# A change to a kernel

A Trainium2 kernel in raw Bass for eight cores. Each change is traced through the code before it is run; then its result is given, and at the end why.

## The inputs

From the reference program:

~~~python
kernel_name = 'mk_seq_preln_d2_jaxref_1024_3ebe4b'
~~~

The reference program's inputs, by name, type and shape, before any split over the cores:

~~~text
L0_attn_x: float32 [8, 2048, 1024]
L0_attn_norm_scale: float32 [1024]
L0_attn_w_in: float32 [1024, 4256]
L0_attn_conv_weight: float32 [4, 2048]
L0_attn_conv_bias: float32 [2048]
L0_attn_A_log: float32 [32]
L0_attn_dt_bias: float32 [32]
L0_attn_w_out: float32 [2048, 1024]
L0_ffn_W1: float32 [4096, 1024]
L0_ffn_b1: float32 [4096]
L0_ffn_W2: float32 [1024, 4096]
L0_ffn_b2: float32 [1024]
L1_attn_Wq: float32 [1024, 1024]
L1_attn_Wk: float32 [1024, 1024]
L1_attn_Wv: float32 [1024, 1024]
L1_attn_Wg: float32 [1024, 1024]
L1_attn_bg: float32 [1024]
L1_attn_Wo: float32 [1024, 1024]
L1_ffn_w_gate: int32 [3072, 1024]
L1_ffn_w_up: int32 [3072, 1024]
L1_ffn_w_down: int32 [1024, 3072]
~~~

## The kernel

This version passes the check below. Parts that the changes do not touch are left out, as marked.

~~~python
from contextlib import ExitStack
import numpy as np
import concourse.bass as bass
import concourse.mybir as mybir
from concourse.bass_utils import run_bass_kernel_spmd
from concourse.alu_op_type import AluOpType as ALU
F32 = mybir.dt.float32
BF16 = mybir.dt.bfloat16
I32 = mybir.dt.int32
AF = mybir.ActivationFunctionType
AX = mybir.AxisListType
D = 1024
T = 2048
DI = 2048
NH = 32
KC = 8
TILE = 512
PHASES = "ABCD"
class Scope:
    def __init__(self, nc, main, prefix):
        self.nc, self.main, self.prefix = nc, main, prefix
        self.stack = ExitStack()
    def sb(self, name, shape, dtype):
        return self.stack.enter_context(self.nc.sbuf_tensor(self.prefix + name, shape, dtype))
    def ps(self, name, shape, dtype):
        return self.stack.enter_context(self.nc.psum_tensor(self.prefix + name, shape, dtype))
    def sems(self, names):
        return {n: self.main.enter_context(self.nc.semaphore(self.prefix + n)) for n in names.split()}
    def close(self):
        self.stack.close()
def phase_A(nc, main, G):
    ntiles = T // TILE
    NQ = 4
    NG = 6
    NS = 8
    NU = 50
    P = Scope(nc, main, "pA_")
    xr, sid, sidb = G["xr"], G["sid"], G["sidb"]
# ... lines 39 to 46 left out
    late = ext("A_late", [128, TILE])
    lrow = ext("A_lrow", [8, TILE])
# ... lines 49 to 55 stand in the diff
    sbm = [P.sb(f"sbm{i}", [128, TILE + 4], BF16) for i in range(4)]
    halo = P.sb("halo", [128, 64], BF16)
# ... lines 58 to 64 stand in the diff
    stateb = [P.sb(f"stateb{i}", [128, DI], BF16) for i in range(2)]
    ring = [P.sb(f"ring{i}", [128, 1024], BF16) for i in range(NS)]
# ... lines 67 to 91 left out
    U = Scope(nc, main, "pAu_")
# ... lines 93 to 95 left out
    U = Scope(nc, main, "pAv_")
    xq = [U.sb(f"xq{i}", [128, TILE], BF16) for i in range(4)]
    t1 = [U.sb(f"t1_{i}", [128, TILE], F32) for i in range(2)]
    rms, var = t1
    U.close()
    eps = G["eps"]
    onesD = G["onesD"]
    U = Scope(nc, main, "pAp_")
    bank = [U.ps(f"bank{i}", [128, 512], F32) for i in range(8)]
    U.close()
    U = Scope(nc, main, "pAq_")
    bankb = [U.ps(f"bankb{i}", [128, 1024], BF16) for i in range(8)]
    U.close()
    stat = bank[6:8]
    expb = (bank[0], bank[5])
    gate_first = (3, 4, 5, 0, 2, 3)
    S = P.sems("d_ini d_late d_x0 d_x0b d_x1 d_x2 d_x3 d_c0 d_c1 d_c2 d_c3 d_c4 d_c5 d_w0 d_w1 d_w2 d_w3 d_w4 d_w5 d_w6 d_w7 "
               "d_L v_sel v_ini a_eA v_eA a_xq p_st a_ln v_ln v_xn g_res "
               "p_pj a_pj a_cx v_cv a_cv a_dt v_dt p_ms v_ms a_bt p_gt a_gt p_hT v_X v_X2 p_sU v_st a_sb g_dec "
               "d_s0 d_s1 a_ws p_E a_E v_M p_y a_y g_CE v_yg p_w p_o v_o")
    G["ring"] = [S["d_w%d" % k] for k in range(NS)], 16 * NU * ntiles // NS
    def load_piece(e, k):
        if k >= 2:
            e.wait_ge(S["a_ws"], k - 1)
        e.dma_start(ws[k % 2][:], G["B_piece"](k)).then_inc(S["d_s%d" % (k % 2)], 16)
    AFTER_SCAN = {38: 10, 40: 11, 44: 12, 46: 13, 48: 14, 49: 15}
    def x_tile(i, c):
        return xr[:, c * T + i * TILE:c * T + (i + 1) * TILE]
    CASTS = (0, 2, 6, 10, 18, 34)
    def nth_E(m):
# ... lines 126 to 133 stand in the diff
            return S["p_pj"], 18 * i + u + 1
        if u < 34:
            return S["p_gt"], 16 * i + u - 17
# ... lines 137 to 139 left out
    def sp(e):
        xv = xr[:].rearrange("p (c t) -> p c t", c=KC)
        xi = G["x_in"].rearrange("(c p) t -> p c t", p=128)
        e.dma_start(xv[:, 0:4, 0:TILE], xi[:, 0:4, 0:TILE]).then_inc(S["d_x0"], 16)
        e.dma_start(xv[:, 4:8, 0:TILE], xi[:, 4:8, 0:TILE]).then_inc(S["d_x0b"], 16)
        for i in range(ntiles):
            for u in range(NU):
# ... lines 147 to 169 left out
                if n >= NS:
                    e.wait_ge(*unit_used(n - NS))
                e.dma_start(ring[n % NS][:], wt[u]).then_inc(S["d_w%d" % (n % NS)], 16)
    def norm_sums(e, i, j):
# ... lines 174 to 180 stand in the diff
        if i > 0:
            e.wait_ge(S["g_res"], 24 * i)
            e.wait_ge(S["v_xn"], 16 * i)
        e.activation(mean[:], stat[0][:, 0:TILE], AF.Copy).then_inc(S["a_ln"], 1)
        e.wait_ge(S["a_ln"], b + 1)
        e.activation(rms[:], mean[:], AF.Square).then_inc(S["a_ln"], 1)
        e.wait_ge(S["v_ln"], 4 * i + 1)
        e.activation(rstd[:], var[:], AF.Ln, bias=eps[:, 0:1]).then_inc(S["a_ln"], 1)
        e.wait_ge(S["a_ln"], b + 3)
        e.activation(rstd[:], rstd[:], AF.Exp, scale=-0.5).then_inc(S["a_ln"], 1)
        e.wait_ge(S["v_ln"], 4 * i + 3)
# ... lines 192 to 197 stand in the diff
                     accum_out=G["acc"][:, k:k + 1]).then_inc(S["a_ws"], 1)
    def conv_silu(e, i, c):
# ... lines 200 to 204 left out
    def gate_silu(e, i, j):
        n = 16 * i + j
        r = gate_first[j] if j < NG else (j - NG) % 6
        e.wait_ge(S["p_gt"], n + 1)
        if n >= NG:
            e.wait_ge(S["v_yg"], n - NG + 1)
        e.activation(sg[n % NG][:], bank[r][:, 0:TILE], AF.Silu).then_inc(S["a_gt"], 1)
    def exp_L(e, i, p):
# ... lines 213 to 216 left out
        e.activation(eb[n % 2][:], expb[nth_eL(p) % 2][:, 0:TILE], AF.Exp, scale=-1.0).then_inc(S["a_E"], 1)
    def y_out(e, i, b):
        q, k = divmod(b, 4)
        e.wait_ge(S["p_y"], 32 * i + 2 * b + 2)
        dst = hb[:].rearrange("p (j t) -> p j t", j=16)[:, 4 * k:4 * k + 4, q * 128:(q + 1) * 128]
        e.activation(dst, bank[2 + b % 2][:, 0:TILE].rearrange("p (j t) -> p j t", j=4),
                     AF.Copy).then_inc(S["a_y"], 1)
    def state_cast(e, i, q):
        n = 4 * i + q
        e.wait_ge(S["v_st"], 2 * n + 2)
        if n >= 1:
            e.wait_ge(S["p_y"], 8 * n)
        dst = stateb[(n + 1) % 2][:].rearrange("p (j f c) -> p j f c", j=16, f=2)
# ... lines 230 to 233 left out
    def act(e):
# ... lines 235 to 250 left out
        for i in range(ntiles):
# ... lines 252 to 267 left out
            for c in range(16):
# ... lines 269 to 276 left out
                e.activation(cvt[n % 2][:], src[:, 0:TILE], AF.Identity, scale=scw[:, 4 * c + 3:4 * c + 4],
                             bias=scb[:, c:c + 1]).then_inc(S["a_pj"], 1)
                if c == 1:
# ... lines 280 to 283 left out
                    e.activation(Lst[0:32, :], R2[:], AF.Copy, scale=-1.0).then_inc(S["a_dt"], 1)
                    e.activation(R1[:], R2[:], AF.Exp).then_inc(S["a_dt"], 1)
                if c == 2:
                    e.wait_ge(S["v_dt"], 10 * i + 9)
                    e.activation(R3[:], R3[:], AF.Exp).then_inc(S["a_dt"], 1)
# ... lines 289 to 294 left out
            e.activation(BT[:], bankb[2][:, 0:256], AF.Copy).then_inc(S["a_bt"], 1)
            for j in range(NG):
# ... lines 297 to 299 left out
            for m in range(32):
# ... lines 301 to 303 left out
                e.activation(Ef[m % 4][:], expb[nth_E(m) % 2][:, 0:TILE], AF.Exp).then_inc(S["a_E"], 1)
# ... lines 305 to 309 left out
                    state_cast(e, i, m // 8)
                if m % 3 == 0 and m > 0:
# ... lines 312 to 327 stand in the diff
        e.wait_ge(S["a_ln"], 6 * i + 2)
        e.tensor_tensor(var[:], stat[1][:, 0:TILE], rms[:], ALU.subtract).then_inc(S["v_ln"], 1)
        e.wait_ge(S["a_ln"], 6 * i + 4)
        e.tensor_tensor(rms[:], rstd[:], rstd[:], ALU.mult).then_inc(S["v_ln"], 1)
        e.wait_ge(S["v_ln"], b + 2)
        e.tensor_tensor(var[:], rms[:], var[:], ALU.mult).then_inc(S["v_ln"], 1)
        e.wait_ge(S["a_ln"], 6 * i + 6)
        e.tensor_tensor(stat[1][:, 0:TILE], rstd[:], var[:], ALU.mult).then_inc(S["v_ln"], 1)
        if i > 0:
            e.wait_ge(S["p_gt"], 16 * i)
    def norm_chunk(e, i, c):
        n = 16 * i + 2 * c
        e.tensor_tensor(t1[c % 2][:], x_tile(i, c), stat[0][:, 0:TILE], ALU.subtract).then_inc(S["v_xn"], 1)
        if c == 0:
            e.wait_ge(S["v_ln"], 4 * i + 4)
# ... lines 343 to 353 stand in the diff
        e.wait_ge(S["a_dt"], 7 * i + 2)
        e.tensor_scalar(R0[:], R0[:], sdtb[:, 0:1], 0.0, ALU.add, ALU.max).then_inc(S["v_dt"], 1)
        e.wait_ge(S["a_dt"], 7 * i + 4)
        e.wait_ge(S["v_dt"], b + 1)
        e.tensor_tensor(R0[:], R0[:], R1[:], ALU.add).then_inc(S["v_dt"], 1)
        e.wait_ge(S["v_dt"], b + 2)
        e.tensor_scalar(R1[:], R0[:], negA[:, 0:1], None, ALU.mult, ALU.bypass).then_inc(S["v_dt"], 1)
        e.wait_ge(S["v_dt"], b + 3)
        for q in range(NQ):
            e.tensor_tensor_scan(R2[:, q * 128:(q + 1) * 128], ones32[:], R1[:, q * 128:(q + 1) * 128],
                                 zero32[:, 0:1], ALU.mult, ALU.add).then_inc(S["v_dt"], 1)
    def dt_second(e, i):
        e.wait_ge(S["a_dt"], 7 * i + 5)
        e.wait_ge(S["v_dt"], 10 * i + 7)
        e.scalar_tensor_tensor(Lst[32:64, :], R2[:], -1.0, Lst[0:32, :], ALU.mult,
                               ALU.subtract).then_inc(S["v_dt"], 1)
        L4 = R2[:].rearrange("p (q t) -> p q t", q=NQ)
        e.tensor_tensor(R3[:].rearrange("p (q t) -> p q t", q=NQ), L4[:, :, 127:128].broadcast_to([NH, NQ, 128]),
                        L4, ALU.subtract).then_inc(S["v_dt"], 1)
        e.wait_ge(S["a_dt"], 7 * i + 6)
        e4 = R1[:].rearrange("p (q t) -> p q t", q=NQ)
        e.tensor_tensor(eLd[:].rearrange("p (q j) -> p q j", q=NQ), bcast(spick[:], [NH, NQ, 16], 1),
                        e4[:, :, 127:128].broadcast_to([NH, NQ, 16]), ALU.mult).then_inc(S["v_dt"], 1)
# ... lines 377 to 407 left out
    def dve(e):
# ... lines 409 to 429 left out
        for i in range(ntiles):
# ... lines 431 to 446 left out
            for m in range(32):
# ... lines 448 to 452 left out
                e.tensor_tensor(Mb[m % 4][:].rearrange("p (h t) -> p h t", h=4),
                                Ef[m % 4][:].rearrange("p (h t) -> p h t", h=4),
                                bcast(bank[1][:, q * 128:(q + 1) * 128], [128, 4, 128], 1),
                                ALU.mult).then_inc(S["v_M"], 1)
                if g == 1:
                    e.wait_ge(S["p_sU"], n + 1)
                    e.wait_ge(S["g_dec"], n + 1)
                    for b in range(2):
                        e.tensor_tensor(state[:, 512 * b:512 * b + 512], state[:, 512 * b:512 * b + 512],
                                        bank[6 + b][:, 0:512], ALU.add).then_inc(S["v_st"], 1)
# ... lines 463 to 467 left out
            for j in range(16):
                e.wait_ge(S["a_gt"], 16 * i + j + 1)
                hj = hb[:, j * TILE:(j + 1) * TILE]
                e.tensor_tensor(hj, hj, sg[(16 * i + j) % NG][:], ALU.mult).then_inc(S["v_yg"], 1)
            if i + 1 < ntiles:
                norm_dve(e, i + 1)
                for c in range(KC):
# ... lines 475 to 481 stand in the diff
        e.wait_ge(S["d_x0b"], 16)
        e.dma_start(wt[2:6], W[2:6]).then_inc(S["d_c1"], 16)
# ... lines 484 to 487 left out
        for i in range(ntiles):
            for c in range(KC):
                b = 24 * i + 3 * c
                tmp = ptmp[c % 2]
                if c == 0:
                    e.wait_ge(S["a_ln"], 6 * i + 4)
                e.tensor_tensor(tmp[:], x_tile(i, c), mean[:], ALU.subtract).then_inc(S["g_res"], 1)
                e.wait_ge(S["g_res"], b + 1)
                e.tensor_tensor(tmp[:], tmp[:], rstd[:], ALU.mult).then_inc(S["g_res"], 1)
                e.wait_ge(S["g_res"], b + 2)
                e.wait_ge(S["v_xn"], 16 * i + 2 * c + 1)
                e.tensor_tensor(x_tile(i, c), x_tile(i, c), tmp[:], ALU.add).then_inc(S["g_res"], 1)
# ... lines 500 to 504 left out
            for pc in range(16):
# ... lines 506 to 508 left out
                if pc % 4 == 2:
                    e.wait_ge(S["v_ms"], 2 * i + 1)
                    if n >= 1:
                        e.wait_ge(S["v_st"], 2 * n)
# ... lines 513 to 523 left out
    def norm_pe(e, i, j):
        e.wait_ge(S["a_xq"], 16 * i + j + 1)
        e.matmul(stat[j % 2][:, 0:TILE], onesD[:], xq[(16 * i + j) % 4][:], start=(j < 2),
                 stop=(j >= 14)).then_inc(S["p_st"], 1)
# ... lines 528 to 562 left out
    def pe(e):
# ... lines 564 to 567 left out
        for i in range(ntiles):
# ... lines 569 to 610 left out
            for m in range(32):
# ... lines 612 to 635 left out
                for k in range(2):
                    j = 2 * g + k
                    col = ((m % 2) * 2 + k) * 128
                    dst = bank[2 + (m // 2) % 2][:, col:col + 128]
# ... lines 640 to 644 left out
                    op = e.matmul(dst, stateb[n % 2][:, j * 128:(j + 1) * 128],
# ... lines 646 to 654 left out
            for j in range(NG, 16):
                r = j - NG
# ... lines 657 to 662 left out
                elif r == 4:
                    e.wait_ge(S["v_X2"], 8 * (i + 1))
# ... lines 665 to 682 stand in the diff
                    for f in range(8):
# ... lines 684 to 703 stand in the diff
        if half == 0 and i > 0:
            e.wait_ge(S["v_xn"], 16 * i)
        for c in range(KC):
            e.wait_ge(S["a_xq"], 16 * i + 2 * c + half + 1)
            op = e.matmul(L["stat"][half][:, 0:TILE], L["onesD"][:],
                          L["xq"][:, (2 * c + half) * TILE:(2 * c + half + 1) * TILE],
                          start=(c == 0), stop=(c == KC - 1))
        op.then_inc(S["p_st"], 1)
def norm_act(e, S, i, L):
    e.wait_ge(S["p_st"], 2 * i + 1)
    if i > 0:
        e.wait_ge(S["v_var"], i)
    e.activation(L["m2"][:], L["stat"][0][:, 0:TILE], AF.Square).then_inc(S["a_m2"], 1)
    e.wait_ge(S["v_var"], i + 1)
    if i > 0:
        e.wait_ge(S["v_xn"], 16 * i)
# ... lines 720 to 733 stand in the diff
            e.wait_ge(S["a_rs"], 2 * i + 2)
            if free is not None:
                e.wait_ge(*free)
        e.wait_ge(S["v_xn"], n + 1)
        e.tensor_tensor(xn[:, c * TILE:(c + 1) * TILE], L["t1"][c % 2][:], L["rstd"][:],
                        ALU.mult).then_inc(S["v_xn"], 1)
def phase_B(nc, main, G, before):
    ntiles = T // TILE
    FF = 4096
    NFC = FF // 128
    NS = 8
    NW = 6
    LEAD = 6
    P = Scope(nc, main, "pB_")
    xr = G["xr"]
# ... lines 749 to 756 stand in the diff
    wsg = [P.sb(f"wsg{i}", [128, 1024], BF16) for i in range(3)]
    tot = P.sb("tot", [128, 2], F32)
# ... lines 759 to 763 left out
    L["stat"] = [P.ps(f"stat{i}", [128, 512], F32) for i in range(2)]
    S = P.sems("d_ini d_s0 d_s1 d_s2 d_s3 d_s4 d_s5 d_t0 d_t1 d_t2 d_t3 d_t4 d_t5 d_t6 d_t7 "
               "v_ini v_sc p_sc a_sg v_tn a_xq p_st a_m2 v_var a_rs v_xn p_h a_h p_o v_o")
    d_w, w0 = G["ring"]
    def place(r):
        return ("up", "down")[r // 8 % 2], r // 16, r % 8
    def piece(m):
        kind, h, k = place(m // 2)
        unit = 8 * h + k if kind == "up" else 16 + 2 * k + h
        return G["B_piece"](2 * unit + m % 2)
# ... lines 774 to 782 left out
    def load_unit(e, n):
        e.wait_ge(*unit_used(n - NS))
        e.wait_ge(S["d_t%d" % (n % NS)], 64)
        e.dma_start(ring[n % NS][:], wt[n % 32]).then_inc(d_w[n % NS], 16)
    def store_unit(e, n):
        e.wait_ge(S["v_tn"], 2 * n + 2)
        e.dma_start(wt[n], ring[n % NS][:]).then_inc(S["d_t%d" % (n % NS)], 16)
    def bank_free(e, g):
        if g >= 6:
# ... lines 792 to 794 left out
            else:
                e.wait_ge(S["v_o"], 16 * b + r - 32 + 1)
    def sp(e):
# ... lines 798 to 811 left out
    def signs(e, n):
        for m in (2 * n, 2 * n + 1):
            e.wait_ge(S["d_s%d" % (m % NW)], 16 * (m // NW + 1))
# ... lines 815 to 829 stand in the diff
            signs(e, n)
        for p in range(2):
            for r in range(32):
# ... lines 833 to 835 left out
                if kind == "up":
                    for g in range(4 * k, 4 * k + 4):
                        fc = 16 * h + g // 2
                        e.wait_ge(S["p_h"], 64 * p + 32 * h + g + 1)
# ... lines 840 to 847 stand in the diff
        for w in range(5):
            e.wait_ge(S["p_h"], (66, 74, 82, 98, 106)[w])
            G["cast_C"](e, w)
    def ternary(e, n):
        if n >= NS:
            e.wait_ge(*unit_used(n - NS))
            e.wait_ge(S["d_t%d" % (n % NS)], 16 * (n // NS))
        for m in (2 * n, 2 * n + 1):
            e.wait_ge(S["a_sg"], m + 1)
            e.scalar_tensor_tensor(ring[n % NS][:, (m % 2) * 1024:(m % 2 + 1) * 1024], ws[m % NW][:], bound(m),
                                   wsg[m % 3][:], ALU.is_gt, ALU.min).then_inc(S["v_tn"], 1)
    def add_down(e, p, r):
# ... lines 860 to 862 left out
        for a in range(2):
            i = 2 * p + a
            g = 2 * k + a
            xc = xr[:, k * T + i * TILE:k * T + (i + 1) * TILE]
            src = pkm[(96 * p + 48 * h + 32 + g) % 6][:, 0:TILE]
            e.wait_ge(S["p_o"], 32 * p + 16 * h + g + 1)
            if h == 0:
                e.scalar_tensor_tensor(xc, src, sb2[:, k:k + 1], xc, ALU.add, ALU.add).then_inc(S["v_o"], 1)
            else:
                e.tensor_tensor(xc, xc, src, ALU.add).then_inc(S["v_o"], 1)
    def dve(e):
# ... lines 874 to 876 left out
        e.reduce_sum(tot[:], G["acc"][:].rearrange("p (w m) -> p w m", w=2), axis=AX.X).then_inc(S["v_sc"], 1)
        e.wait_ge(S["p_sc"], 1)
        e.tensor_scalar(thr[:], pkm[0][:, 0:2], 1.0 / (FF * D), 1e-8, ALU.mult, ALU.max).then_inc(S["v_sc"], 1)
# ... lines 880 to 887 stand in the diff
        for p in range(2):
            for r in range(32):
                if r >= 2:
                    add_down(e, p, r - 2)
# ... lines 892 to 899 stand in the diff
        if n < 32:
            e.wait_ge(S["v_tn"], 2 * n + 2)
        else:
            e.wait_ge(d_w[n % NS], w0 + 16 * (n // NS - 3))
    def pe(e):
        for sem, v in before:
            e.wait_ge(sem, v)
# ... lines 907 to 914 stand in the diff
                kind, h, k = place(r)
                n = 32 * p + r
                base = 96 * p + 48 * h
                unit_there(e, n)
# ... lines 919 to 926 stand in the diff
                                          ring[n % NS][:, b * 1024 + c * 128:b * 1024 + (c + 1) * 128],
                                          xn[a][:, c * TILE:(c + 1) * TILE], start=(c == 0), stop=(c == KC - 1))
                        op.then_inc(S["p_h"], 1)
                else:
                    for a in range(2):
                        g = 32 + 2 * k + a
                        bank_free(e, base + g)
                        for f in range(16):
                            if k == 0:
                                e.wait_ge(S["a_h"], 64 * p + 32 * h + 2 * f + a + 1)
                            op = e.matmul(pkm[(base + g) % 6][:, 0:TILE], ring[n % NS][:, f * 128:(f + 1) * 128],
                                          hb[:, (2 * f + a) * TILE:(2 * f + a + 1) * TILE],
# ... lines 939 to 948 stand in the diff
    xr, onesD, eps = G["xr"], G["onesD"], G["eps"]
    W = G["cws"]
    cast = G["S_cast"]
    bgT = nc.dram_tensor("C_bgT", [128, KC], F32, kind="ExternalInput").ap()
    xn = P.sb("xn", [128, KC * T], BF16)
    Wv = P.sb("Wv", [128, KC * D], BF16)
    Wq = P.sb("Wq", [128, KC * D], BF16)
    Wg = P.sb("Wg", [128, KC * D], BF16)
    KVb = P.sb("KVb", [128, D], BF16)
    KS = P.sb("KS", [128, D], BF16)
    mean = P.sb("mean", [128, TILE], F32)
    var = P.sb("var", [128, TILE], F32)
    rstd = P.sb("rstd", [128, TILE], F32)
    t1 = [P.sb(f"t1_{i}", [128, TILE], F32) for i in range(2)]
    et = [P.sb(f"et{i}", [128, TILE], F32) for i in range(3)]
    xq = [P.sb(f"xq{i}", [128, TILE], BF16) for i in range(8)]
    sbg = P.sb("sbg", [128, KC], F32)
    U = Scope(nc, main, "pCu_")
    Wk = U.sb("Wk", [128, KC * D], BF16)
    U.close()
    Z = Scope(nc, main, "pCv_")
    zs = Z.sb("zs", [128, KC * TILE], F32)
    U = Scope(nc, main, "pCw_")
    kt = U.sb("kt", [128, 4 * D], BF16)
    vA = U.sb("vA", [128, 4 * 8 * 130], BF16)
    U.close()
    U = Scope(nc, main, "pCx_")
    qb = U.sb("qb", [128, KC * TILE], BF16)
    gT = U.sb("gT", [128, KC * TILE], BF16)
    U.close()
    Z.close()
    bank = [P.ps(f"bank{i}", [128, 512], F32) for i in range(8)]
    kvb, stat, rb = bank[0:3], bank[3:5], bank[5:8]
    S = P.sems("d_bg d_k0 d_k1 d_v0 d_v1 d_q d_g d_o v_ini a_xq p_st a_ln v_ln v_xn "
               "p_kv v_k1 a_k v_k a_v p_acc a_kv p_q v_q1 a_q v_q p_den v_den a_z p_g a_g v_zg p_num v_o2 p_w v_w")
# ... lines 984 to 990 stand in the diff
        o = (fc // 4) * 4096 + k * 512 + (fc % 4) * 128
        return w[:, o:o + 128]
    def sp(e):
# ... lines 994 to 1009 left out
        e.wait_ge(S["p_kv"], 16 * ntiles)
# ... lines 1011 to 1037 stand in the diff
                for half in range(2):
                    n = 8 * i + 2 * tc + half
                    e.wait_ge(S["v_k1"], n + 1)
                    e.activation(et[n % 3][:], et[n % 3][:], AF.Exp).then_inc(S["a_k"], 1)
                if i + 1 < ntiles and tc < 2:
                    for j in range(8 * tc, 8 * tc + 4):
                        norm_sums(e, i + 1, j)
                for half in range(2):
# ... lines 1046 to 1049 left out
                    dst = vA[:, tc * 1040 + half * 520:tc * 1040 + half * 520 + 520].rearrange("p (h c) -> p h c", c=65)
                    e.activation(dst[:, :, 0:64], rb[n % 3][:, 0:512].rearrange("p (h c) -> p h c", c=64),
                                 AF.Copy).then_inc(S["a_v"], 1)
                if i + 1 < ntiles and tc < 2:
                    for j in range(8 * tc + 4, 8 * tc + 8):
                        norm_sums(e, i + 1, j)
                if i + 1 < ntiles and tc == 2:
                    norm_scales(e, i + 1)
        e.wait_ge(S["p_acc"], 4 * ntiles)
        e.wait_ge(S["v_ini"], 2)
        for b in range(3):
            w = 3 if b < 2 else 2
            src = kvb[b][:, 0:130 * w].rearrange("p (j c) -> p j c", c=130)
            for half in range(2):
                r = slice(64 * half, 64 * half + 64)
                dst = KVb[r, 384 * b:384 * b + 128 * w].rearrange("p (j f c) -> p j f c", f=2, c=64)[:, :, half, :]
                e.activation(dst, src[r, :, 65 * half:65 * half + 64], AF.Copy).then_inc(S["a_kv"], 1)
                dst = KS[r, 384 * b:384 * b + 128 * w].rearrange("p (j f c) -> p j f c", f=2, c=64)[:, :, half, :]
                e.activation(dst, src[r, :, 65 * half + 64:65 * half + 65].broadcast_to([64, w, 64]),
                             AF.Copy).then_inc(S["a_kv"], 1)
        e.wait_ge(S["d_bg"], 16)
        for i in range(ntiles):
# ... lines 1072 to 1082 left out
            for j in range(KC):
# ... lines 1084 to 1087 left out
                e.activation(gT[:, j * TILE:(j + 1) * TILE], g_bank(m)[:, 0:TILE], AF.Sigmoid,
                             bias=sbg[:, j:j + 1]).then_inc(S["a_g"], 1)
# ... lines 1090 to 1101 left out
    def bank_free(e, i, r):
# ... lines 1103 to 1105 left out
        for j in range(8):
# ... lines 1107 to 1112 left out
            elif order("num", j) == r2:
                e.wait_ge(S["v_o2"], 8 * i2 + j + 1)
# ... lines 1115 to 1128 stand in the diff
        n = 16 * i + 4 * tc + half
        m = 8 * i + 2 * tc + half
# ... lines 1131 to 1133 left out
        e.tensor_scalar(et[m % 3][:], rb[n % 3][:, 0:512], 0.0, None, ALU.min, ALU.bypass).then_inc(S["v_k1"], 1)
    def k_out(e, i, tc, half):
# ... lines 1136 to 1140 left out
        e.scalar_tensor_tensor(kt[:, tc * D + half * 512:tc * D + half * 512 + 512], rb[n % 3][:, 0:512], 0.0,
                               et[m % 3][:], ALU.max, ALU.add).then_inc(S["v_k"], 1)
    def dve(e):
        for sem, v in before:
            e.wait_ge(sem, v)
# ... lines 1146 to 1154 stand in the diff
                    k_elu(e, i, tc, half)
                for half in range(2):
                    k_out(e, i, tc, half)
                if i + 1 < ntiles and tc == 2:
                    norm_var(e, i + 1)
                    for c in range(4):
                        norm_chunk(e, i + 1, c)
                if i + 1 < ntiles and tc == 3:
                    for c in range(4, 8):
                        norm_chunk(e, i + 1, c)
        for i in range(ntiles):
# ... lines 1166 to 1175 left out
            for j in range(KC):
                m = 8 * i + j
                e.wait_ge(S["p_den"], m + 1)
                e.tensor_scalar(zs[:, j * TILE:(j + 1) * TILE], bank[order("den", j) % 8][:, 0:TILE], 8.0, 8e-6,
                                ALU.mult, ALU.max).then_inc(S["v_den"], 1)
            for j in range(KC):
# ... lines 1182 to 1185 left out
                e.tensor_tensor(z, z, gT[:, j * TILE:(j + 1) * TILE], ALU.mult).then_inc(S["v_zg"], 1)
                e.wait_ge(S["v_zg"], m + 1)
                e.wait_ge(S["p_num"], m + 1)
                e.tensor_tensor(qb[:, j * TILE:(j + 1) * TILE], bank[order("num", j) % 8][:, 0:TILE], z,
                                ALU.mult).then_inc(S["v_o2"], 1)
            for dm in range(KC):
                e.wait_ge(S["p_w"], 8 * i + dm + 1)
                e.tensor_tensor(x_tile(i, dm), x_tile(i, dm), bank[order("out", dm) % 8][:, 0:TILE],
                                ALU.add).then_inc(S["v_w"], 1)
    def q_out(e, i, fc):
# ... lines 1196 to 1199 left out
        e.scalar_tensor_tensor(qb[:, fc * TILE:(fc + 1) * TILE], bank[order("q", fc) % 8][:, 0:TILE], 0.0,
                               et[m % 3][:], ALU.max, ALU.add).then_inc(S["v_q"], 1)
    def pool(e):
        for sem, v in before:
            e.wait_ge(sem, v)
        for i in range(4):
# ... lines 1206 to 1215 stand in the diff
        e.wait_ge(S["v_k"], 8 * i + 2 * tc + 2)
        e.wait_ge(S["a_v"], 8 * i + 2 * tc + 2)
# ... lines 1218 to 1221 left out
                          skip_group_check=True)
        op.then_inc(S["p_acc"], 1)
# ... lines 1224 to 1233 stand in the diff
                    w, half = (Wk, Wv)[s // 2], s % 2
                    if i == 0 and tc == 0:
                        e.wait_ge(S[("d_k0", "d_k1", "d_v0", "d_v1")[s]], 16)
                    if n >= 3:
                        i2, r2 = divmod(n - 3, 16)
                        m2 = 8 * i2 + 2 * (r2 // 4) + r2 % 2 + 1
                        if r2 % 4 < 2:
                            e.wait_ge(S["v_k"], m2)
# ... lines 1242 to 1248 stand in the diff
                if tc > 0:
                    kv_sums(e, i, tc - 1)
                elif i > 0:
                    kv_sums(e, i - 1, 3)
                if i + 1 < ntiles and tc < 2:
                    for j in range(8 * tc, 8 * tc + 8):
                        norm_pe(e, i + 1, j)
        kv_sums(e, ntiles - 1, 3)
        e.wait_ge(S["a_v"], 8 * ntiles)
        for i in range(ntiles):
            if i == 0:
                e.wait_ge(S["d_q"], 32)
            for fc in range(KC):
# ... lines 1262 to 1265 left out
                for k in range(KC):
                    op = e.matmul(bank[r % 8][:, 0:TILE], block(Wq, k, fc), xs(i, k), start=(k == 0), stop=(k == KC - 1))
# ... lines 1268 to 1300 left out
    return dict(sp=sp, act=act, dve=dve, pool=pool, pe=pe, end=[(S["v_w"], 8 * ntiles)])
def phase_D(nc, main, G, before):
    ntiles = T // TILE
# ... lines 1304 to 1306 left out
    P = Scope(nc, main, "pD_")
    xr, x_out = G["xr"], G["x_out"]
    x_out_r = x_out.rearrange("(c p) t -> p c t", p=128)
    xr_r = xr[:].rearrange("p (c t) -> p c t", c=KC)
    wgus, wds, C = G["wgus"], G["wds"], G["S_cast"]
    L = norm_tensors(P, G)
    xn = [P.sb(f"xn{i}", [128, KC * TILE], BF16) for i in range(2)]
# ... lines 1314 to 1318 left out
    L["stat"] = [P.ps(f"stat{i}", [128, 512], F32) for i in range(2)]
    S = P.sems("d_fin a_xq p_st a_m2 v_var a_rs v_xn "
               "p_g p_u a_g v_h p_o v_o")
# ... lines 1322 to 1335 left out
    def sp(e):
# ... lines 1337 to 1357 left out
        for dm in range(KC):
            e.wait_ge(S["v_o"], 8 * (ntiles - 1) + dm + 1)
            e.dma_start(x_out_r[:, dm, T - TILE:T], xr_r[:, dm, T - TILE:T]).then_inc(S["d_fin"], 16)
        e.wait_ge(S["d_fin"], 16 * (ntiles - 1 + KC))
    def act(e):
# ... lines 1363 to 1367 left out
        for i in range(ntiles):
            for fc in range(NFC):
# ... lines 1370 to 1375 left out
                e.activation(gs[n % 3][:], bank(56 * i + 2 * fc)[:, 0:TILE], AF.Silu,
                             scale=1.0 / 127.0).then_inc(S["a_g"], 1)
# ... lines 1378 to 1382 left out
    def dve(e):
# ... lines 1384 to 1386 left out
        for i in range(ntiles):
# ... lines 1388 to 1395 left out
            if i + 1 < ntiles:
                free = (S["p_u"], 24 * i) if i > 0 else None
                norm_dve(e, S, i + 1, xr, L, xn[(i + 1) % 2], free)
            for dm in range(KC):
                xc = xr[:, dm * T + i * TILE:dm * T + (i + 1) * TILE]
# ... lines 1401 to 1434 left out
    return dict(sp=sp, act=act, dve=dve, pool=pool, pe=pe, end=[(S["v_o"], 8 * ntiles)])
def build_fused(phases=PHASES):
    nc = bass.Bass("TRN2", target_bir_lowering=False)
    main = ExitStack()
    P = Scope(nc, main, "")
    x_in = nc.dram_tensor("x_in", [D, T], F32, kind="ExternalInput").ap()
    identf = nc.dram_tensor("identf", [128, 128], F32, kind="ExternalInput").ap()
    x_out = nc.dram_tensor("x_out", [D, T], F32, kind="ExternalOutput").ap()
    xr = P.sb("xr", [128, KC * T], F32)
    sid = P.sb("sid", [128, 128], F32)
    sidb = P.sb("sidb", [128, 128], BF16)
    onesD = P.sb("onesD", [128, 128], BF16)
    eps = P.sb("eps", [128, 1], F32)
    S = P.sems("d_id v_init d_fin")
    wgu = nc.dram_tensor("D_wgu", [24, 128, 2048], I32, kind="ExternalInput").ap()
    wd = nc.dram_tensor("D_wd", [8, 128, 3072], I32, kind="ExternalInput").ap()
    wgus = nc.dram_tensor("D_wgu_scr", [24, 128, 2048], BF16).ap()
    wds = nc.dram_tensor("D_wd_scr", [8, 128, 3072], BF16).ap()
    cw = nc.dram_tensor("C_W", [5, 2, 128, 4096], F32, kind="ExternalInput").ap()
    cws = nc.dram_tensor("C_W_scr", [5, 2, 128, 4096 + 64], BF16).ap()[:, :, :, 0:4096]
# ... lines 1455 to 1461 stand in the diff
    G["B_piece"] = piece_B
    def cast_C(e, w):
# ... lines 1464 to 1470 left out
        e.dma_start(wds[2 * i:2 * i + 2], wd[2 * i:2 * i + 2]).then_inc(S_cast["d_cd"], 16)
    G["cast_C"], G["cast_D"] = cast_C, cast_D
# ... lines 1473 to 1478 stand in the diff
        done = part["end"]
        parts.append(part)
    block = main.enter_context(nc.Block())
    @block.sync
    def _(e):
        e.dma_start(sid[:], identf).then_inc(S["d_id"], 16)
        for part in parts:
            part["sp"](e)
        if "D" not in phases:
            for sem, v in done:
                e.wait_ge(sem, v)
            e.dma_start(x_out.rearrange("(c p) t -> p c t", p=128),
                        xr[:].rearrange("p (c t) -> p c t", c=KC)).then_inc(S["d_fin"], 16)
# ... lines 1492 to 1498 left out
    def _(e):
# ... lines 1500 to 1502 left out
        e.memset(eps[:], 1e-5).then_inc(S["v_init"], 1)
# ... lines 1504 to 1517 left out
def _units_A(w_in, w_out):
    pad = np.zeros((D, 32), np.float32)
    B, C = w_in[:, 4128:4192], w_in[:, 4192:4256]
# ... lines 1521 to 1536 left out
def _prep_inputs(inputs):
# ... lines 1538 to 1565 left out
    xs = np.asarray(inputs["L0_attn_x"], np.float32)
# ... lines 1567 to 1578 left out
~~~

## The check

Each version is built for the chip and then run in the instruction-level simulator with its race detector on. The run must end, and the outputs must be finite and agree with the reference within bounds. A version can fail by a data race, a semaphore race, a deadlock, NaN or inf, wrong values, a read of memory that it has not written, or a refusal by the build. The simulator fills memory that was never written with NaN and refuses most reads of bytes that still belong to an earlier tile. The race detector takes semaphore waits and drains, with what follows from them, as order. Queue order serves between TensorE's matmuls and transposes, except in the row-tile case below; on another engine it does not order a compute instruction's write after an earlier compute instruction's read, whatever the distance. It also counts as data races, when nothing orders them, two engines on one PSUM bank and 32-partition quadrant, reads included; two matmuls from different row tiles of one tiling mode into one bank and quadrant; and two Pool instructions in which different Q7 cores both read or both write the same 16 partitions, the cores being counted from each operand's start partition. A wait on an engine's compute instruction covers its earlier compute instructions. Most reads of SBUF or PSUM bytes last written under another tensor's name are refused, padding included.

## Change 1, to the kernel above

~~~diff
--- before.py
+++ after.py
@@ -49,7 +49,11 @@
     pick = ext("A_pick", [NH, 16])
     halfs = ext("A_half", [NH, 128])
     wt = nc.dram_tensor("A_wt_scr", [NU, 128, 1024 + 32], BF16).ap()[:, :, 0:1024]
-    xn = P.sb("xn", [128, KC * TILE], BF16)
+    xn = G["xn0"]
+    U = Scope(nc, main, "pAx_")
+    xn1 = U.sb("xn1", [128, KC * TILE], BF16)
+    U.close()
+    Xd = [P.sb(f"Xd{i}", [128, 16 * 192], BF16) for i in range(2)]
     mean = P.sb("mean", [128, TILE], F32)
     rstd = P.sb("rstd", [128, TILE], F32)
     ptmp = [P.sb(f"ptmp{i}", [128, TILE], F32) for i in range(2)]
@@ -58,7 +62,6 @@
     ws = [P.sb(f"ws{i}", [128, 1024], F32) for i in range(2)]
     hb = P.sb("hb", [128, 16 * TILE], BF16)
     sg = [P.sb(f"sg{i}", [128, TILE], BF16) for i in range(NG)]
-    Xd = [P.sb(f"Xd{i}", [128, 16 * 192], BF16) for i in range(2)]
     Rh = P.sb("Rh", [72, NH * 128], BF16)
     Lst = P.sb("Lst", [72, TILE], BF16)
     state = P.sb("state", [128, 1024], F32)
@@ -126,8 +129,8 @@
         return 4 + m + max(0, min((m - 1) // 2, 12))
     def nth_eL(p):
         return p if p < 4 else 7 + 3 * (p - 4)
-    def out_bank(dm):
-        return bank[(10 + dm) % 6] if dm < 6 else bank[dm]
+    def out_bank(i, dm):
+        return bank[(10 + dm) % 6] if dm < 6 or i == ntiles - 1 else bank[dm]
     def unit_used(n):
         i, u = divmod(n, NU)
         if u < 18:
@@ -174,7 +177,7 @@
         n = 16 * i + j
         if n >= 4:
             e.wait_ge(S["p_st"], n - 3)
-        e.activation(xq[n % 4][:], x_tile(i, j // 2), AF.Square if j % 2 else AF.Copy).then_inc(S["a_xq"], 1)
+        e.activation(xq[n % 4][:], x_tile(i % ntiles, j // 2), AF.Square if j % 2 else AF.Copy).then_inc(S["a_xq"], 1)
     def norm_scales(e, i):
         b = 6 * i
         e.wait_ge(S["p_st"], 16 * i + 15)
@@ -192,6 +195,17 @@
         e.activation(var[:], var[:], AF.Ln, bias=epsr[:, 0:1]).then_inc(S["a_ln"], 1)
         e.wait_ge(S["a_ln"], b + 5)
         e.activation(var[:], var[:], AF.Exp, scale=-0.5).then_inc(S["a_ln"], 1)
+    def plain_scales(e, a):
+        n = ntiles + a
+        b = 6 * ntiles + 3 * a
+        e.wait_ge(S["p_st"], 16 * n + 15)
+        e.wait_ge(S["v_xn"], 16 * n)
+        e.wait_ge(S["g_res"], 24 * ntiles)
+        e.activation(rms[:], stat[0][:, 0:TILE], AF.Square).then_inc(S["a_ln"], 1)
+        e.wait_ge(S["v_ln"], 4 * ntiles + a + 1)
+        e.activation(rstd[:], var[:], AF.Ln, bias=eps[:, 0:1]).then_inc(S["a_ln"], 1)
+        e.wait_ge(S["a_ln"], b + 2)
+        e.activation(rstd[:], rstd[:], AF.Exp, scale=-0.5).then_inc(S["a_ln"], 1)
     def sum_piece(e, k):
         e.wait_ge(S["d_s%d" % (k % 2)], 16 * (k // 2 + 1))
         e.activation(ws[k % 2][:], ws[k % 2][:], AF.Abs,
@@ -312,16 +326,22 @@
                     sum_piece(e, 16 * i + m // 3 - 1)
             y_out(e, i, 15)
             for j in range(NG, 16):
-                if i + 1 < ntiles and j < NG + 8:
-                    if j == NG:
+                if j < NG + 8:
+                    if j == NG and i + 1 < ntiles:
                         e.wait_ge(S["d_x%d" % (i + 1)], 16)
                     norm_sums(e, i + 1, 2 * (j - NG))
                     norm_sums(e, i + 1, 2 * (j - NG) + 1)
                 gate_silu(e, i, j)
             if i + 1 < ntiles:
                 norm_scales(e, i + 1)
+            else:
+                plain_scales(e, 0)
+                for j in range(16):
+                    norm_sums(e, ntiles + 1, j)
             for k in range(16 * i + 10, 16 * i + 16):
                 sum_piece(e, k)
+                if i + 1 == ntiles and k % 16 == 12:
+                    plain_scales(e, 1)
     def norm_dve(e, i):
         b = 4 * i
         e.wait_ge(S["p_st"], 16 * i + 16)
@@ -343,11 +363,23 @@
         e.wait_ge(S["v_xn"], n + 1)
         e.scalar_tensor_tensor(xn[:, c * TILE:(c + 1) * TILE], t1[c % 2][:], snsc[:, c:c + 1], stat[1][:, 0:TILE],
                                ALU.mult, ALU.mult).then_inc(S["v_xn"], 1)
+    def plain_dve(e, a, dst):
+        n = ntiles + a
+        b = 6 * ntiles + 3 * a
+        e.wait_ge(S["p_st"], 16 * n + 16)
+        e.wait_ge(S["a_ln"], b + 1)
+        e.tensor_tensor(var[:], stat[1][:, 0:TILE], rms[:], ALU.subtract).then_inc(S["v_ln"], 1)
+        e.wait_ge(S["p_gt"], 16 * ntiles)
+        e.wait_ge(S["a_ln"], b + 3)
+        for c in range(KC):
+            e.tensor_tensor(t1[c % 2][:], x_tile(a, c), stat[0][:, 0:TILE], ALU.subtract).then_inc(S["v_xn"], 1)
+            e.wait_ge(S["v_xn"], 16 * n + 2 * c + 1)
+            e.tensor_tensor(dst[:, c * TILE:(c + 1) * TILE], t1[c % 2][:], rstd[:], ALU.mult).then_inc(S["v_xn"], 1)
     def add_out(e, i, dm):
         if dm == 0:
             e.wait_ge(S["g_res"], 24 * (i + 1))
         e.wait_ge(S["p_o"], 8 * i + dm + 1)
-        e.tensor_tensor(x_tile(i, dm), x_tile(i, dm), out_bank(dm)[:, 0:TILE], ALU.add).then_inc(S["v_o"], 1)
+        e.tensor_tensor(x_tile(i, dm), x_tile(i, dm), out_bank(i, dm)[:, 0:TILE], ALU.add).then_inc(S["v_o"], 1)
     def dt_first(e, i):
         b = 10 * i
         e.wait_ge(S["a_pj"], 18 * i + 1)
@@ -475,7 +507,12 @@
                     norm_chunk(e, i + 1, c)
                     if c >= 5:
                         add_out(e, i, c - 5)
-            for dm in range(3 if i + 1 < ntiles else 0, KC):
+            else:
+                plain_dve(e, 0, xn)
+                for dm in range(4):
+                    add_out(e, i, dm)
+                plain_dve(e, 1, xn1)
+            for dm in range(3 if i + 1 < ntiles else 4, KC):
                 add_out(e, i, dm)
     def pool(e):
         e.dma_start(wt[0:2], W[0:2]).then_inc(S["d_c0"], 16)
@@ -665,18 +702,22 @@
                 else:
                     e.wait_ge(S["a_gt"], 16 * i + j - 5)
                 project(e, i, 18 + j, bank[r % 6]).then_inc(S["p_gt"], 1)
-                if i + 1 < ntiles and r < 8:
+                if r < 8:
                     if r == 0:
                         e.wait_ge(S["v_st"], 8 * (i + 1))
                     norm_pe(e, i + 1, 2 * r)
                     norm_pe(e, i + 1, 2 * r + 1)
             for dm in range(KC):
+                if i + 1 == ntiles and dm == 4:
+                    e.wait_ge(S["v_xn"], 16 * (ntiles + 1))
+                    for j in range(16):
+                        norm_pe(e, ntiles + 1, j)
                 if dm < 6:
                     e.wait_ge(S["a_gt"], 16 * i + 11 + dm)
                 elif i + 1 < ntiles:
                     e.wait_ge(S["v_xn"], 16 * (i + 2))
                 else:
-                    e.wait_ge(S["v_st"], 8 * (i + 1))
+                    e.wait_ge(S["v_o"], 8 * i + dm - 5)
                 for half in range(2):
                     n = NU * i + 34 + 2 * dm + half
                     e.wait_ge(S["d_w%d" % (n % NS)], 16 * (n // NS + 1))
@@ -684,20 +725,21 @@
                         j = 8 * half + f
                         if dm == 0:
                             e.wait_ge(S["v_yg"], 16 * i + j + 1)
-                        op = e.matmul(out_bank(dm)[:, 0:TILE], ring[n % NS][:, f * 128:(f + 1) * 128],
+                        op = e.matmul(out_bank(i, dm)[:, 0:TILE], ring[n % NS][:, f * 128:(f + 1) * 128],
                                       hb[:, j * TILE:(j + 1) * TILE], start=(j == 0), stop=(j == 15))
                     op.then_inc(S["p_w" if half == 0 else "p_o"], 1)
     P.close()
-    return dict(sp=sp, act=act, dve=dve, pool=pool, pe=pe, end=[(S["v_o"], 8 * ntiles), (S["a_ws"], 64)])
+    return dict(sp=sp, act=act, dve=dve, pool=pool, pe=pe, end=[(S["v_o"], 8 * ntiles), (S["a_ws"], 64), (S["v_xn"], 16 * (ntiles + 2))])
 def norm_tensors(P, G):
     return dict(onesD=G["onesD"], eps=G["eps"], xq=P.sb("xq", [128, 16 * TILE], BF16),
                 m2=P.sb("m2", [128, TILE], F32), var=P.sb("var", [128, TILE], F32),
                 rstd=P.sb("rstd", [128, TILE], F32), t1=[P.sb(f"t1_{i}", [128, TILE], F32) for i in range(2)])
-def norm_cast(e, S, i, j, xr, L):
+def norm_cast(e, S, i, j, xr, L, tile=None):
+    tile = i if tile is None else tile
     if j == 0 and i > 0:
         e.wait_ge(S["p_st"], 2 * i)
     c = j // 2
-    e.activation(L["xq"][:, j * TILE:(j + 1) * TILE], xr[:, c * T + i * TILE:c * T + (i + 1) * TILE],
+    e.activation(L["xq"][:, j * TILE:(j + 1) * TILE], xr[:, c * T + tile * TILE:c * T + (tile + 1) * TILE],
                  AF.Square if j % 2 else AF.Copy).then_inc(S["a_xq"], 1)
 def norm_pe(e, S, i, L):
     for half in range(2):
@@ -720,14 +762,15 @@
     e.activation(L["rstd"][:], L["var"][:], AF.Ln, bias=L["eps"][:, 0:1]).then_inc(S["a_rs"], 1)
     e.wait_ge(S["a_rs"], 2 * i + 1)
     e.activation(L["rstd"][:], L["rstd"][:], AF.Exp, scale=-0.5).then_inc(S["a_rs"], 1)
-def norm_dve(e, S, i, xr, L, xn, free):
+def norm_dve(e, S, i, xr, L, xn, free, tile=None):
+    tile = i if tile is None else tile
     e.wait_ge(S["p_st"], 2 * i + 2)
     e.wait_ge(S["a_m2"], i + 1)
     if i > 0:
         e.wait_ge(S["a_rs"], 2 * i - 1)
     e.tensor_tensor(L["var"][:], L["stat"][1][:, 0:TILE], L["m2"][:], ALU.subtract).then_inc(S["v_var"], 1)
     for c in range(KC):
-        xc = xr[:, c * T + i * TILE:c * T + (i + 1) * TILE]
+        xc = xr[:, c * T + tile * TILE:c * T + (tile + 1) * TILE]
         n = 16 * i + 2 * c
         e.tensor_tensor(L["t1"][c % 2][:], xc, L["stat"][0][:, 0:TILE], ALU.subtract).then_inc(S["v_xn"], 1)
         if c == 0:
@@ -749,8 +792,8 @@
     b1T = nc.dram_tensor("B_b1T", [128, NFC], F32, kind="ExternalInput").ap()
     b2T = nc.dram_tensor("B_b2T", [128, KC], F32, kind="ExternalInput").ap()
     wt = nc.dram_tensor("B_wt_scr", [32, 128, 2048], BF16).ap()
+    xn = [G["xn0"], P.sb("xn1", [128, KC * TILE], BF16)]
     L = norm_tensors(P, G)
-    xn = [P.sb(f"xn{i}", [128, KC * TILE], BF16) for i in range(2)]
     hb = P.sb("hb", [128, 32 * TILE], BF16)
     ring = [P.sb(f"ring{i}", [128, 2048], BF16) for i in range(NS)]
     ws = [P.sb(f"ws{i}", [128, 1024], F32) for i in range(NW)]
@@ -815,15 +858,13 @@
             if m >= 3:
                 e.wait_ge(S["v_tn"], m - 2)
             e.activation(wsg[m % 3][:], ws[m % NW][:], AF.Sign, bias=bound(m)).then_inc(S["a_sg"], 1)
-    def norm_tile(e, i):
+    def norm_tile(e, n):
         for j in range(16):
-            norm_cast(e, S, i, j, xr, L)
-        norm_act(e, S, i, L)
+            norm_cast(e, S, n, j, xr, L, (n + 2) % 4)
+        norm_act(e, S, n, L)
     def act(e):
         for sem, v in before:
             e.wait_ge(sem, v)
-        for i in range(2):
-            norm_tile(e, i)
         e.wait_ge(S["d_ini"], 32)
         e.wait_ge(S["v_sc"], 3)
         for n in range(LEAD):
@@ -840,8 +881,10 @@
                         e.activation(hb[:, g * TILE:(g + 1) * TILE], pkm[(96 * p + 48 * h + g) % 6][:, 0:TILE], AF.Gelu,
                                      bias=sb1[:, fc:fc + 1]).then_inc(S["a_h"], 1)
                 if p == 0 and r == 25:
-                    for i in range(2, 4):
-                        norm_tile(e, i)
+                    for n in range(2):
+                        norm_tile(e, n)
+                if p == 1 and r == 25:
+                    norm_tile(e, 2)
     def pool(e):
         for sem, v in before:
             e.wait_ge(sem, v)
@@ -880,8 +923,6 @@
         e.wait_ge(S["v_sc"], 2)
         e.tensor_scalar(thr[:], thr[:], 0.5, None, ALU.mult, ALU.bypass).then_inc(S["v_sc"], 1)
         e.wait_ge(S["v_sc"], 3)
-        for i in range(2):
-            norm_dve(e, S, i, xr, L, xn[i], None)
         e.wait_ge(S["d_ini"], 32)
         for n in range(LEAD):
             ternary(e, n)
@@ -892,8 +933,10 @@
                 if p == 0 and r + LEAD < 32:
                     ternary(e, r + LEAD)
                 if p == 0 and r in (28, 30):
-                    i = r // 2 - 12
-                    norm_dve(e, S, i, xr, L, xn[i % 2], (S["p_h"], 64))
+                    n = r // 2 - 14
+                    norm_dve(e, S, n, xr, L, xn[n], (S["p_h"], 64), n + 2)
+                if p == 1 and r == 28:
+                    norm_dve(e, S, 2, xr, L, xn[0], (S["p_h"], 128), 0)
             add_down(e, p, 30)
             add_down(e, p, 31)
     def unit_there(e, n):
@@ -907,8 +950,6 @@
         e.wait_ge(S["v_ini"], 1)
         e.wait_ge(S["v_sc"], 1)
         e.matmul(pkm[0][:, 0:2], onesf[:], tot[:], start=True, stop=True).then_inc(S["p_sc"], 1)
-        for i in range(2):
-            norm_pe(e, S, i, L)
         e.wait_ge(S["v_sc"], 2)
         for p in range(2):
             for r in range(32):
@@ -919,8 +960,8 @@
                 if kind == "up":
                     for g in range(4 * k, 4 * k + 4):
                         b, a = g // 2 % 2, g % 2
-                        if r == 0 and b == 0:
-                            e.wait_ge(S["v_xn"], 16 * (2 * p + a + 1))
+                        if p == 1 and r == 0 and b == 0:
+                            e.wait_ge(S["v_xn"], 16 * (a + 1))
                         bank_free(e, base + g)
                         for c in range(KC):
                             op = e.matmul(pkm[(base + g) % 6][:, 0:TILE],
@@ -939,10 +980,12 @@
                                           start=(f == 0), stop=(f == 15))
                         op.then_inc(S["p_o"], 1)
                 if p == 0 and r in (26, 29):
-                    norm_pe(e, S, 2 + (r - 26) // 3, L)
+                    norm_pe(e, S, (r - 26) // 3, L)
+                if p == 1 and r == 26:
+                    norm_pe(e, S, 2, L)
     G["ring"] = d_w, w0 + 16 * 32 // NS
     P.close()
-    return dict(sp=sp, act=act, dve=dve, pool=pool, pe=pe, end=[(S["v_o"], 64)])
+    return dict(sp=sp, act=act, dve=dve, pool=pool, pe=pe, end=[(S["v_o"], 64), (S["v_xn"], 48)])
 def phase_C(nc, main, G, before):
     ntiles = T // TILE
     P = Scope(nc, main, "pC_")
@@ -984,7 +1027,7 @@
     def x_tile(i, c):
         return xr[:, c * T + i * TILE:c * T + (i + 1) * TILE]
     def xs(i, k):
-        return xn[:, k * T + i * TILE:k * T + (i + 1) * TILE]
+        return xn[:, (i * KC + k) * TILE:(i * KC + k + 1) * TILE]
     def half_of(w, h):
         return w[:, 4096 * h:4096 * h + 4096]
     def block(w, k, fc):
@@ -1011,27 +1054,24 @@
         for h in range(2):
             e.dma_start(half_of(Wv, h), W[4, h]).then_inc(S["d_o"], 16)
     def norm_sums(e, i, j):
-        n = 16 * i + j
+        n = 16 * (i - 1) + j
         if n >= 8:
             e.wait_ge(S["p_st"], n - 7)
         e.activation(xq[n % 8][:], x_tile(i, j // 2), AF.Square if j % 2 else AF.Copy).then_inc(S["a_xq"], 1)
     def norm_scales(e, i):
-        e.wait_ge(S["p_st"], 16 * i + 16)
-        if i > 0:
-            e.wait_ge(S["v_xn"], 16 * i)
+        e.wait_ge(S["p_st"], 16 * i)
+        if i > 1:
+            e.wait_ge(S["v_xn"], 16 * (i - 1))
         e.activation(mean[:], stat[0][:, 0:TILE], AF.Copy).then_inc(S["a_ln"], 1)
-        e.wait_ge(S["a_ln"], 4 * i + 1)
+        e.wait_ge(S["a_ln"], 4 * i - 3)
         e.activation(rstd[:], mean[:], AF.Square).then_inc(S["a_ln"], 1)
-        e.wait_ge(S["v_ln"], i + 1)
+        e.wait_ge(S["v_ln"], i)
         e.activation(rstd[:], var[:], AF.Ln, bias=eps[:, 0:1]).then_inc(S["a_ln"], 1)
-        e.wait_ge(S["a_ln"], 4 * i + 3)
+        e.wait_ge(S["a_ln"], 4 * i - 1)
         e.activation(rstd[:], rstd[:], AF.Exp, scale=-0.5).then_inc(S["a_ln"], 1)
     def act(e):
         for sem, v in before:
             e.wait_ge(sem, v)
-        for j in range(16):
-            norm_sums(e, 0, j)
-        norm_scales(e, 0)
         e.wait_ge(S["v_ini"], 1)
         for i in range(ntiles):
             for tc in range(4):
@@ -1115,14 +1155,14 @@
             elif order("out", j) == r2:
                 e.wait_ge(S["v_w"], 8 * i2 + j + 1)
     def norm_var(e, i):
-        e.wait_ge(S["p_st"], 16 * i + 16)
-        e.wait_ge(S["a_ln"], 4 * i + 2)
+        e.wait_ge(S["p_st"], 16 * i)
+        e.wait_ge(S["a_ln"], 4 * i - 2)
         e.tensor_tensor(var[:], stat[1][:, 0:TILE], rstd[:], ALU.subtract).then_inc(S["v_ln"], 1)
     def norm_chunk(e, i, c):
-        n = 16 * i + 2 * c
+        n = 16 * (i - 1) + 2 * c
         e.tensor_tensor(t1[c % 2][:], x_tile(i, c), mean[:], ALU.subtract).then_inc(S["v_xn"], 1)
         if c == 0:
-            e.wait_ge(S["a_ln"], 4 * i + 4)
+            e.wait_ge(S["a_ln"], 4 * i)
         e.wait_ge(S["v_xn"], n + 1)
         e.tensor_tensor(xs(i, c), t1[c % 2][:], rstd[:], ALU.mult).then_inc(S["v_xn"], 1)
     def k_elu(e, i, tc, half):
@@ -1146,9 +1186,6 @@
         e.memset(vA[:], 1.0).then_inc(S["v_ini"], 1)
         e.memset(KVb[:], 0.0)
         e.memset(KS[:], 0.0).then_inc(S["v_ini"], 1)
-        norm_var(e, 0)
-        for c in range(KC):
-            norm_chunk(e, 0, c)
         for i in range(ntiles):
             for tc in range(4):
                 for half in range(2):
@@ -1206,10 +1243,10 @@
             e.wait_ge(S["p_kv"], 12 + 16 * i)
             G["cast_D"](e, i)
     def norm_pe(e, i, j):
-        if j == 0 and i > 0:
-            e.wait_ge(S["v_ln"], i)
-            e.wait_ge(S["a_ln"], 4 * (i - 1) + 1)
-        e.wait_ge(S["a_xq"], 16 * i + j + 1)
+        if j == 0 and i > 1:
+            e.wait_ge(S["v_ln"], i - 1)
+            e.wait_ge(S["a_ln"], 4 * (i - 2) + 1)
+        e.wait_ge(S["a_xq"], 16 * (i - 1) + j + 1)
         e.matmul(stat[j % 2][:, 0:TILE], onesD[:], xq[(16 * i + j) % 8][:], start=(j < 2),
                  stop=(j >= 14)).then_inc(S["p_st"], 1)
     def kv_sums(e, i, tc):
@@ -1224,10 +1261,9 @@
     def pe(e):
         for sem, v in before:
             e.wait_ge(sem, v)
-        for j in range(16):
-            norm_pe(e, 0, j)
         for i in range(ntiles):
-            e.wait_ge(S["v_xn"], 16 * (i + 1))
+            if i > 0:
+                e.wait_ge(S["v_xn"], 16 * i)
             for tc in range(4):
                 for s in range(4):
                     n = 16 * i + 4 * tc + s
@@ -1242,7 +1278,7 @@
                         else:
                             e.wait_ge(S["a_v"], m2)
                     for k in range(KC):
-                        op = e.matmul(rb[n % 3][:, 0:512], xn[:, k * T + i * TILE + tc * 128:k * T + i * TILE + tc * 128 + 128],
+                        op = e.matmul(rb[n % 3][:, 0:512], xs(i, k)[:, tc * 128:tc * 128 + 128],
                                       w[:, 4096 * half + k * 512:4096 * half + k * 512 + 512],
                                       start=(k == 0), stop=(k == KC - 1))
                     op.then_inc(S["p_kv"], 1)
@@ -1455,7 +1491,9 @@
     wB = nc.dram_tensor("B_W", [32, 128, 2048], F32, kind="ExternalInput").ap()
     acc = P.sb("acc", [128, 64], F32)
     S_cast = P.sems("d_cgu d_cd d_cc")
-    G = dict(xr=xr, sid=sid, sidb=sidb, onesD=onesD, eps=eps,
+    Z = Scope(nc, main, "")
+    xn0 = Z.sb("xn0", [128, KC * TILE], BF16)
+    G = dict(xr=xr, xn0=xn0, sid=sid, sidb=sidb, onesD=onesD, eps=eps,
              x_in=x_in, d_id=S["d_id"], x_out=x_out, wgus=wgus, wds=wds, cws=cws, acc=acc, S_cast=S_cast)
     def piece_B(m):
         return wB[m // 2][:, (m % 2) * 1024:(m % 2 + 1) * 1024]
@@ -1473,6 +1511,8 @@
     done = [(S["v_init"], 1)]
     parts = []
     for name, make in (("A", phase_A), ("B", phase_B), ("C", phase_C), ("D", phase_D)):
+        if name == "C":
+            Z.close()
         if name not in phases:
             continue
         part = make(nc, main, G) if name == "A" else make(nc, main, G, done)
~~~

### Trace

1. The diff in order.
 - Phase A allocations: `xn` becomes `G["xn0"]`; `xn1` (8192 B per partition) is opened in scope `pAx_` and closed; `Xd` moves up over those bytes.
 - `out_bank(i, dm)`: the last tile uses banks (10+dm)%6 throughout.
 - ACT in A: `norm_sums` takes x tile i % 4; `plain_scales` is new; the last tile also runs norm sums for indices 4 and 5.
 - DVE in A: `plain_dve` writes `xn` and `xn1`; `add_out` is split around it.
 - PE in A: `norm_pe` for indices 4 and 5, and a new wait for dm 6 and 7. `end` gains v_xn 96.
 - Phase B: `xn = [G["xn0"], P.sb("xn1", ...)]`; norms 0 and 1 now serve tiles 2 and 3, and norm 2 serves tile 0 for phase C. The initial norms go.
 - Phase C: `xs` becomes tile-major, the norm of tile 0 is removed, and counts shift by one tile.
 - Build: scope `Z` holds `xn0` and is closed before C.

2. Does the last tile of A hang on `p_st` and `a_xq`? For n=64, ACT waits p_st 61, and 64 is already reached by index 3. For n=68 it waits p_st 65, incremented by `norm_pe(4,0)` after the r=0 projection, whose r=0 norm needs v_st 32. ACT issues sums 2(j-6) and 2(j-6)+1 before gate j, so the pairs advance with PE. At the end a_xq=80 and p_st=80. This closes.

3. Do the counts of `plain_scales(0)` and `plain_dve(0)` meet? b=24. ACT waits p_st 79, v_xn 64 and g_res 96, all reachable, and Square gives a_ln 25. DVE waits p_st 80 and a_ln 25, and subtract gives v_ln 17. ACT waits 4*4+0+1=17, then Ln gives 26 and Exp 27. DVE waits b+3=27. Eight chunks take v_xn from 64 to 80.

4. Is `t1` overwritten early, since `rms, var = t1`? The chunk at c=0 writes `t1[0]`=rms after a_ln 27, which follows v_ln 17 and so the subtract that read rms. At c=1 var is overwritten, after Ln has read it. At c=2 the read of `t1[0]` is the op numbered 66, and the wait at c=1 was for 67. At c=7 the same pattern holds. Writing `xn` follows `e.wait_ge(S["p_gt"], 16 * ntiles)`, so every projection has read the old contents.

5. Index 5: is there a cycle between PE, DVE and ACT? PE runs dm 0..3, then waits v_xn 80, which DVE reaches from step 3 without PE's later work. ACT's n=84 waits p_st 81, given by `norm_pe(5,0)`. p_st ends at 96. `plain_scales(1)` comes after piece 12; `AFTER_SCAN` loads that at u=44, where `load_piece` waits a_ws 59, which ACT reaches after its sums of index 5; the units that PE uses before the dm 4 stop (34 to 41) are loaded before u=44. Its a_ln runs 28, 29, 30 and v_ln is 18; DVE waits 28 and 30. v_xn ends at 96, the `end` value. No cycle.

6. Banks for dm 6 and 7 of the last tile: 16%6=4 and 17%6=5, first used by dm 0 and 1. PE waits v_o 24+1=25 and 26, that is `add_out` 0 and 1, which DVE issues before `plain_dve(1)`. Dm 4 and 5 write banks 2 and 3, other than 6 and 7. Stat banks 6 and 7 are rewritten by index 5 only after v_xn 80, hence after DVE's and ACT's reads. No bank conflict.

7. `xn1` lies over `Xd`. Can PE still read `Xd`? `plain_dve(1)` waits p_st 96, whose matmuls are queued behind the last tile's scan matmuls, and a wait on an engine's compute instruction covers its earlier compute instructions. Ordered.

8. Space: `xn1` in A fits within the 12288 B of `Xd`; B keeps 2 x 8192 B for `xn`; C gets the 8192 B of `xn0` back through `Z.close()`. No sizeable growth.

9. Who writes what B first reads? The removed blocks are B's `norm_dve(e, S, i, xr, L, xn[i], None)` for i=0 and 1. At p=0, r=0, PE now has no v_xn wait, and its first group with a=1 executes a matmul on `xn[a][:, c * TILE:(c + 1) * TILE]`. `xn[1]` is `P.sb("xn1", ...)` with `Scope(nc, main, "pB_")`, so its name is `pB_xn1`. The first write to that name is norm 1, at p=0, r=30: `norm_dve(e, S, n, xr, L, xn[n], (S["p_h"], 64), n + 2)`.

10. The last earlier writer of such bytes is `plain_dve(e, 1, xn1)`, through `U = Scope(nc, main, "pAx_")`, that is `pAx_xn1`. Does equal placement rescue the read? Both tensors are apparently placed to land just above the shared allocations. Even at identical addresses, the bytes were last written under another name, and the check refuses such a read. If the addresses differed, they would hold other data. Either way the a=1 read is not of its own tensor's data. The a=0 read is fine: `G["xn0"]` is one tensor in both phases.

11. The same pattern returns in C. `xs(0, k)` reads the first 8192 B of `pC_xn`, filled in B by norm 2 into `xn[0]`, named `xn0`, and no write under `pC_xn` precedes tile 0's products. This is a second refused handoff, later than the first.

12. Other counts in B and C: B's p=1 waits v_xn 16 and 32 match norms 0 and 1, and `end` is 48. In C, tile 1 gives a_xq 1..16, p_st 16, a_ln 1..4, v_ln 1 and v_xn 16, and PE waits v_xn 16*i. `xq[(16 * i + j) % 8]` equals slot n % 8. These agree.

13. Weighing: the semaphores and overlays in A hold, so the run should reach B. There, on every schedule, PE reads `pB_xn1` over bytes last written as `pAx_xn1`. The forecast is a refusal at that read, ahead of the similar one in C.

Verdict before the run: it reads memory that it has not written, or goes out of bounds (chance of passing: 8 in 100).

### Result

The version read memory that it had not written, or went out of bounds.

~~~text
RuntimeError: Attempt to read data for sbuf tensor pB_xn1 (id: 89) accessed memory that's potentially conflicting with
  - pAx_xn1 (line 24, 
~~~

## Trying a fix

Steps 9 and 10 found this fault: the first `a=1` product reads `pB_xn1` (id 89), while the conflicting `pAx_xn1` (from line 24, where the message is cut) was written by `plain_dve(e, 1, xn1)`. Step 11's twin, `xn0` read as `pC_xn`, is mended too.

~~~diff
--- before.py
+++ after.py
@@ -53,4 +53,5 @@
     U = Scope(nc, main, "pAx_")
     xn1 = U.sb("xn1", [128, KC * TILE], BF16)
+    G["xn1"] = xn1
     U.close()
     Xd = [P.sb(f"Xd{i}", [128, 16 * 192], BF16) for i in range(2)]
@@ -793,5 +794,6 @@
     b2T = nc.dram_tensor("B_b2T", [128, KC], F32, kind="ExternalInput").ap()
     wt = nc.dram_tensor("B_wt_scr", [32, 128, 2048], BF16).ap()
-    xn = [G["xn0"], P.sb("xn1", [128, KC * TILE], BF16)]
+    P.sb("xn1", [128, KC * TILE], BF16)
+    xn = [G["xn0"], G["xn1"]]
     L = norm_tensors(P, G)
     hb = P.sb("hb", [128, 32 * TILE], BF16)
@@ -994,5 +996,6 @@
     cast = G["S_cast"]
     bgT = nc.dram_tensor("C_bgT", [128, KC], F32, kind="ExternalInput").ap()
-    xn = P.sb("xn", [128, KC * T], BF16)
+    xn0 = G["xn0"]
+    xn = P.sb("xn", [128, KC * (T - TILE)], BF16)
     Wv = P.sb("Wv", [128, KC * D], BF16)
     Wq = P.sb("Wq", [128, KC * D], BF16)
@@ -1028,5 +1031,7 @@
         return xr[:, c * T + i * TILE:c * T + (i + 1) * TILE]
     def xs(i, k):
-        return xn[:, (i * KC + k) * TILE:(i * KC + k + 1) * TILE]
+        if i == 0:
+            return xn0[:, k * TILE:(k + 1) * TILE]
+        return xn[:, ((i - 1) * KC + k) * TILE:((i - 1) * KC + k + 1) * TILE]
     def half_of(w, h):
         return w[:, 4096 * h:4096 * h + 4096]
@@ -1512,5 +1517,5 @@
     parts = []
     for name, make in (("A", phase_A), ("B", phase_B), ("C", phase_C), ("D", phase_D)):
-        if name == "C":
+        if name == "D":
             Z.close()
         if name not in phases:
~~~

Phase B reads and rewrites A's own handle, and its unused `pB_xn1` reserves the same 8192 bytes, provided no left-out line of A allocates before `xn1`. Phase C reads tile 0 from `xn0`, held until D, and `pC_xn` shrinks by 8192 bytes, so the totals stay. The waits are untouched. The remaining risks are a left-out line of C that indexes `xn` directly and a later race that the refusal hid. Chance of passing: 83 in 100.

The patched version passed the check.

The pass confirms the shared handles, with the waits as they were. It only quiets the check: by the printed allocations the same bytes and instructions stay, and nothing of the change is given up. The forecast's provisos about left-out lines of A and C were guesses, which the pass bears out. The C hunks were not tested alone, so that fault is not proven. The patched version was not run on a chip. No further place shows.

## Why change 1 failed

The rule that decides the case is stated with the check: most reads of SBUF or PSUM bytes last written under another tensor's name are refused. Before the change, B's initial `norm_dve` calls wrote `xn[0]` and `xn[1]` under B's own names, and PE waited for v_xn 16 and 32 before its first products. The message does not name the reading instruction; that matmul is the likely one. The data itself was ordered by the `end` value 96. If both tensors start at one address, as the pass suggests, a chip, which keeps no tensor names, would read the right values (not run).

The trace in hindsight. The forecast was right, and by the right cause: steps 9 and 10 decided it. Step 10's "apparently placed to land just above the shared allocations" was a guess, as lines near the start of phase A are left out; the message settles that the tensors overlap. Step 5's cycle test leans on left-out lines of `sp` for where the pieces are loaded, and step 7 on left-out reads of `Xd`; the pass of the patched version, which keeps those parts, speaks for both.

Step 11's second fault was not reached in the failing run. In the patched version `xs` returns `xn0[:, k * TILE:(k + 1) * TILE]` for i == 0, so that read goes through the name that B wrote.

To carry over. When a change hands data from one phase to the next through a reused SBUF place, check that the first read goes through the same tensor object that wrote it: under this check, an equal address and a correct wait do not suffice.
